# A change to a kernel

A Trainium2 kernel in raw Bass. Each change is traced through the code before it is run; then its result is given, and at the end why.

## The inputs

From the reference program:

~~~python
kernel_name = 'mk_perceiver_d1_seqx_r2_5db698'
~~~

The reference program's inputs, by name, type and shape:

~~~text
x: float32 [8, 128, 512]
ctx_1024: float32 [8, 2048, 512]
mask_BxS2_bk1: bool [8, 2048]
L0_xattn_Wq: float32 [512, 1024]
L0_xattn_Wkv: float32 [512, 2048]
L0_xattn_Wo: float32 [1024, 512]
L0_xattn_bo: float32 [512]
L0_attn_w_cq: float32 [512, 96]
L0_attn_g_qnorm: float32 [96]
L0_attn_w_dq_nope: float32 [96, 512]
L0_attn_w_dq_rope: float32 [96, 1024]
L0_attn_w_ckv: float32 [512, 32]
L0_attn_g_kvnorm: float32 [32]
L0_attn_w_dk_nope: float32 [32, 512]
L0_attn_w_dv: float32 [32, 512]
L0_attn_w_krope: float32 [512, 64]
L0_attn_w_imp: float32 [512, 1]
L0_attn_w_selk: float32 [512, 1536]
L0_attn_w_selv: float32 [512, 512]
L0_attn_w_wink: float32 [512, 1536]
L0_attn_w_winv: float32 [512, 512]
L0_attn_w_gate: float32 [512, 3]
L0_attn_w_proj: float32 [512, 512]
L0_ffn_Wq: float32 [512, 512]
L0_ffn_Wk_c: float32 [512, 128]
L0_ffn_Wv_c: float32 [512, 128]
L0_ffn_Wk: float32 [128, 512]
L0_ffn_Wv: float32 [128, 512]
L0_ffn_Wo: float32 [512, 512]
L0_ffn_W_shared_in: float32 [512, 2048]
L0_ffn_W_shared_out: float32 [1024, 512]
L0_ffn_W1_shared: float32 [512, 2048]
L0_ffn_W2_experts: float32 [8, 1024, 512]
L0_ffn_Wg_gate: float32 [512, 2]
L0_ffn_We_gate: float32 [512, 8]
L0_ffn_group_bias: float32 [2]
L0_ffn_expert_bias: float32 [8]
L0_ffn_norm1_w: float32 [512]
L0_ffn_norm2_w: float32 [512]
~~~

## The kernel

This version passes the check below. Parts that the changes do not touch are left out, as marked.

~~~python
from contextlib import ExitStack
import numpy as np
import concourse.bass as bass
from concourse import mybir
F32 = mybir.dt.float32
F32R = mybir.dt.float32r
I32 = mybir.dt.int32
U8 = mybir.dt.uint8
ALU = mybir.AluOpType
ACT = mybir.ActivationFunctionType
AX = mybir.AxisListType
P = 128
B = 8
D = 512
# ... lines 15 to 21 left out
BLK = 512
# ... lines 23 to 57 left out
def layernorm_(v, c, out, x, stats, col):
# ... lines 59 to 61 left out
    return v.tensor_scalar(out, x, col[:, 0:1], col[:, 3:4], ALU.subtract, ALU.mult)
# ... lines 63 to 66 left out
def stage_queries(nc, x, wq, wkv, ctx_t, ident, q_hi_d, q_lo_d, WKV, C, RAW):
    (W_hi, W_lo), (C_hi, C_lo) = WKV, C
    with ExitStack() as ctx:
        sb = lambda n, s, d=F32: ctx.enter_context(nc.sbuf_tensor("qa_" + n, s, d))
        sem = lambda n: ctx.enter_context(nc.semaphore("qa_" + n))
        QR = 3
        I = sb("ident", [P, P])
# ... lines 74 to 95 left out
        PIECES += [(W_hi[:, k], W_lo[:, k]) for k in range(KC)]
        PIECES += [tuple(flat(c[:, n]) for c in (C_hi, C_lo)) for n in range(2)]
        raw = lambda n: flat(RAW[:, n % 2])
        @block.sync
        def _(sp):
            def load(n):
                if n >= 2:
                    sp.wait_ge(lo_split, n - 1)
                if n < 2:
                    dst = RAW[:, n].rearrange("p k f -> p (k f)").rearrange("p (k f) -> p k f", k=2)
# ... lines 106 to 108 left out
                else:
                    sp.dma_start(RAW[:, n % 2], ctx_t[n - 2 - KC]).then_inc(raw_in[n % 2], 16)
# ... lines 111 to 135 left out
        def _(g):
            for n, (hi, lo) in enumerate(PIECES):
                g.wait_ge(hi_split, n + 1)
                g.tensor_tensor(lo, raw(n), hi.bitcast(F32), ALU.subtract).then_inc(lo_split, 1)
        @block.vector
        def _(v):
            c = Chain(v, vchain, 0, 0)
            for hb in range(2):
# ... lines 144 to 150 left out
                for b in bs:
                    v.tensor_scalar(X[:, b], X[:, b], mom[:, b, 0:1], rs[:, 1, b:b + 1], ALU.subtract, ALU.mult).then_inc(normed, 1)
                for b in bs:
                    v.wait_ge(xt_hi, b + 1)
                    t_ = slice(b * P, (b + 1) * P)
                    v.tensor_tensor(XT_lo[:, :, t_], ps_t[:, b % 2].rearrange("p (k f) -> p k f", k=KC), XT_hi[:, :, t_].bitcast(F32),
                                    ALU.subtract).then_inc(xt_lo, 1)
            for n in range(NQ):
                v.wait_ge(hi_done, n + 1)
                v.tensor_tensor(QL_[:, n % QR, :], ps_q[:, n % 2, :], QH[:, n % QR, :].bitcast(F32), ALU.subtract).then_inc(lo_done, 1)
        @block.scalar
        def _(a):
            def split(n):
                a.wait_ge(raw_in[n % 2], 16 * (n // 2 + 1))
                a.copy(PIECES[n][0], raw(n)).then_inc(hi_split, 1)
            def turned_hi(b):
                a.wait_ge(turned, b + 1)
                a.copy(XT_hi[:, :, b * P:(b + 1) * P], ps_t[:, b % 2].rearrange("p (k f) -> p k f", k=KC)).then_inc(xt_hi, 1)
            split(0)
            split(1)
            for b in range(B):
                turned_hi(b)
            split(2)
            split(3)
            for n in range(NQ):
# ... lines 176 to 178 left out
                a.copy(QH[:, n % QR, :], ps_q[:, n % 2, :]).then_inc(hi_done, 1)
                if n in (0, 2, 4, 6):
                    split(4 + n // 2)
        @block.tensor
        def _(t_):
# ... lines 184 to 193 left out
            for n, (c, t) in enumerate(GROUPS):
# ... lines 195 to 203 left out
def stage_cross(nc, ctx_t, mask, q_hi_d, q_lo_d, o_t, WKV, C, RAW):
    (W_hi, W_lo), (C_hi, C_lo) = WKV, C
    with ExitStack() as ctx:
        sb = lambda n, s, d=F32: ctx.enter_context(nc.sbuf_tensor(n, s, d))
        sem = lambda n: ctx.enter_context(nc.semaphore(n))
# ... lines 209 to 258 left out
        def has_kv(s, last):
            return not (last and s >= SL - BS + KT)
        def has_split(s, last):
            return s % BS >= KT and not (last and s // BS + 2 >= SLB)
# ... lines 263 to 275 left out
        def _(sp):
            sp.dma_start(mask_u8[:], mask).then_inc(mask_in, 16)
            def load(i, m):
                at = i * (M // BLK) + (m // SLB) * (M // BLK) + m % (M // BLK)
                sp.dma_start(RAW[:, m % 2], ctx_t[bass.ds(at, 1)].rearrange("o p k f -> (o p) k f")).then_inc(raw_in[m % 2], 16)
# ... lines 281 to 295 left out
            def body(i, first, last):
                for s in range(SL):
                    S = i * SL + s
                    if s % BS == 0:
                        m = s // BS + 3
                        if not (last and m >= SLB) and not (first and m < 4):
# ... lines 302 to 306 left out
                    if s == SL // 2 and not last:
# ... lines 308 to 317 left out
        def _(g):
# ... lines 319 to 325 left out
            def group_steps(i, s, first):
                for n in after(s % SL, 3):
                    if n >= 0 or not first:
                        g.wait_ge(es_hi, 4 * i + n + 1)
                        g.tensor_tensor(ES_lo[:], ES[:, n % 2], ES_hi[:].bitcast(F32), ALU.subtract).then_inc(es_lo, 1)
# ... lines 331 to 346 left out
            def body(i, first, last):
                for s in range(SL):
                    S = i * SL + s
                    sums(i, s, first)
                    if has_split(s, last):
                        n, k = s // BS, s % BS - KT
                        g.wait_ge(chi_done, KC * (i * SLB + n) + k + 1)
                        g.tensor_tensor(C_lo[:, n % 2, k, :], RAW[:, n % 2, k, :], C_hi[:, n % 2, k, :].bitcast(F32),
                                        ALU.subtract).then_inc(clo_done, 1)
# ... lines 356 to 367 left out
        def _(a):
            def evac_hi(u, par, kind, n):
                a.wait_ge(proj_done, u + 1)
                a.copy(kv_slice(True, kind, n), ps_view(par, kind)).then_inc(kv_hi, 1)
            for u, (kind, n) in enumerate(AHEAD):
                evac_hi(u, u, kind, n)
            def group_steps(i, s, first):
                s %= SL
                for n in after(s, 2):
                    if n >= 0 or not first:
# ... lines 378 to 381 left out
                        a.copy(ES_hi[:], ES[:, n % 2]).then_inc(es_hi, 1)
                for n in after(s, 3):
                    if n >= 0 or not first:
# ... lines 385 to 389 left out
                        for hh in range(2):
                            a.copy(T1[hh * DH:(hh + 1) * DH], o4[0:DH, :, hh, 1, :]).then_inc(o_copied, 1)
                            a.copy(T2[hh * DH:(hh + 1) * DH], o4[DH:P, :, hh, 0, :]).then_inc(o_copied, 1)
            def body(i, first, last):
                for s in range(SL):
                    S = i * SL + s
                    if s and has_kv(s - 1, last) or s == 0 and not first:
# ... lines 397 to 406 left out
                    if has_split(s, last):
# ... lines 408 to 411 left out
                        a.copy(C_hi[:, n % 2, k, :], RAW[:, n % 2, k, :]).then_inc(chi_done, 1)
# ... lines 413 to 417 left out
        def _(v):
# ... lines 419 to 423 left out
            def evac_lo(kv, u, kind, n):
                v.wait_ge(kv_hi, kv + 1)
                v.tensor_tensor(kv_slice(False, kind, n), ps_view(u, kind), kv_slice(True, kind, n).bitcast(F32),
                                ALU.subtract).then_inc(p_free, 1)
            for u, (kind, n) in enumerate(AHEAD):
# ... lines 429 to 451 left out
            def body(i, first, last):
                for s in range(SL):
# ... lines 454 to 459 left out
                    if s and has_kv(s - 1, last) or s == 0 and not first:
# ... lines 461 to 469 left out
            def exp_lo(i, s):
                v.wait_ge(expd, i * SL + s + 1)
                v.tensor_tensor(E2[:, s % 2, :, 1, :], E[:, s % 2].rearrange("p (j q) -> p j q", j=GRP),
                                E2[:, s % 2, :, 0, :].bitcast(F32), ALU.subtract).then_inc(e_lo, 1)
# ... lines 474 to 479 left out
        def _(t):
            def project(kind, n, hf, cb, par):
                m = 0
                for k in range(KC):
                    for w, c in ((W_lo, C_hi), (W_hi, C_lo), (W_hi, C_hi)):
# ... lines 485 to 513 left out
            for u, (kind, n) in enumerate(AHEAD):
# ... lines 515 to 519 left out
            def body(i, first, last):
                for s in range(SL):
                    S = i * SL + s
                    hf, blk, GL, kt = place(s)
                    if s < 2 or has_kv(s - 2, last):
# ... lines 525 to 529 left out
                    for pr in range(2):
                        c = 2 * GL + pr
                        for n, (k_, q_) in enumerate(((K_lo, Q_hi), (K_hi, Q_lo), (K_hi, Q_hi))):
# ... lines 533 to 537 left out
                    if has_kv(s, last):
# ... lines 539 to 553 left out
GK, GV = G4 * QK, G4 * VH
NW = 2 * GK + 2 * GV
def round_weights(wts, RAW, g):
    at, out = 0, []
    for w, n in zip(wts, (GK, GK, GV, GV)):
        out.append((RAW[:, :, at:at + n], w.rearrange("(k p) n -> p k n", p=P)[:, :, bass.ds(g * n, n)]))
        at += n
    return out
def stage_front(nc, x, o_t, x1_d, wts, tables, keep, ROWS, prefetch):
# ... lines 563 to 565 left out
    with ExitStack() as ctx:
        sb = lambda n, s, d=F32: ctx.enter_context(nc.sbuf_tensor("t_" + n, s, d))
        I = sb("ident", [P, P])
# ... lines 569 to 590 left out
        bank = lambda n, w=512, rows=P: ps[0:rows, n * 512:n * 512 + w]
# ... lines 592 to 596 left out
        names = '''const_in wo_split_hi wo_split_lo vchain setup x_biased ot_hi ot_lo
            xo_done x1_done x_normed x_turned xt_hi xt_lo s3_done s3_copied nq_done nq_turned ck_turned nqt_copied
            gate_done gate_shifted gate_expd kr_done'''.split()
# ... lines 600 to 647 left out
        def _(g):
            g.memset(MEAN[:], 1.0 / P).then_inc(setup, 1)
            for b in range(B):
                par = b % 2
                g.wait_ge(ot_hi, b + 1)
                g.tensor_tensor(OT_lo[:, par], flat(OT[:, par]), OT_hi[:, par].bitcast(F32), ALU.subtract).then_inc(ot_lo, 1)
# ... lines 654 to 658 left out
        def _(a):
            def split(b):
                a.wait_ge(loaded[b % 2], 16 * (b // 2 + 1))
                if b >= 2:
                    a.wait_ge(xo_done, b - 1)
                a.copy(OT_hi[:, b % 2], flat(OT[:, b % 2])).then_inc(ot_hi, 1)
            split(0)
            for j in range(4):
                a.wait_ge(wo_in[j], 16)
                a.copy(flat(WO_hi[:, 2 * j:2 * j + 2]), flat(WO_raw[:, 2 * j:2 * j + 2])).then_inc(wo_split_hi, 1)
            split(1)
            for k in STEPS:
                if k + 2 < B:
                    split(k + 2)
                if 0 <= k - 1 < B:
                    b = k - 1
                    a.wait_ge(x_turned, b + 1)
                    a.copy(XT_hi[:, :, b * P:(b + 1) * P], bank(2 + b % 2).rearrange("p (k f) -> p k f", k=KC)).then_inc(xt_hi, 1)
# ... lines 677 to 679 left out
        def _(v):
            c = Chain(v, vchain, 0, 0)
            link = c.link
            for j in range(4):
                v.wait_ge(wo_split_hi, j + 1)
                v.tensor_tensor(flat(WO_lo[:, 2 * j:2 * j + 2]), flat(WO_raw[:, 2 * j:2 * j + 2]),
                                flat(WO_hi[:, 2 * j:2 * j + 2]).bitcast(F32), ALU.subtract).then_inc(wo_split_lo, 1)
            for k in STEPS:
# ... lines 688 to 699 left out
                if 0 <= k - 1 < B:
# ... lines 701 to 703 left out
                    v.tensor_tensor(XT_lo[:, :, s_], bank(2 + b % 2).rearrange("p (k f) -> p k f", k=KC), XT_hi[:, :, s_].bitcast(F32),
                                    ALU.subtract).then_inc(xt_lo, 1)
# ... lines 706 to 712 left out
            for r, s_ in enumerate((slice(0, QL), slice(QL, QL + KVL))):
# ... lines 714 to 717 left out
            for r, s_ in enumerate((slice(0, QL), slice(QL, QL + KVL))):
# ... lines 719 to 723 left out
            v.tensor_tensor(gs[:, 0], bank(6, 3 * B).rearrange("p (b g) -> p b g", b=B), ms[:, 0, 0:B].unsqueeze(2).broadcast_to([P, B, 3]),
                            ALU.subtract).then_inc(gate_shifted, 1)
# ... lines 726 to 742 left out
        def _(t):
            for k in STEPS:
# ... lines 745 to 754 left out
                            mm = t.matmul(bank(b % 2), o[:, b % 2, kk * P:(kk + 1) * P], w[:, kk, :], start=n == 0, stop=n == 23)
                            n += 1
                    mm.then_inc(xo_done, 1)
                if 0 <= k - 1 < B:
                    b = k - 1
                    if b == 0:
                        t.wait_ge(ident_in, 16)
                    t.wait_ge(x_normed, b + 1)
                    if b >= 2:
                        t.wait_ge(xt_lo, b - 1)
                    for kk in range(KC):
                        mm = t.transpose(bank(2 + b % 2)[:, kk * P:(kk + 1) * P], XN[:, b % 2, kk * P:(kk + 1) * P], I[:])
                    mm.then_inc(x_turned, 1)
                if 0 <= k - 2 < B:
                    b = k - 2
                    if b == 0:
                        t.wait_ge(const_in, 16 * NC)
                        t.wait_ge(setup, 1)
                    t.wait_ge(xt_lo, b + 1)
                    if b >= 2:
                        t.wait_ge(s3_copied, b - 1)
                    for kk in range(KC):
                        for n, xt in enumerate((XT_lo, XT_hi)):
                            mm = t.matmul(bank(4 + b % 2, NS), xt[:, kk, b * P:(b + 1) * P].bitcast(F32), WS[:, kk, :],
                                          start=kk == 0 and n == 0, stop=kk == KC - 1 and n == 1)
                    mm.then_inc(s3_done, 1)
            t.wait_ge(s3_copied, B)
            t.matmul(bank(6, 3 * B), MEAN[:], S3[:, :, NS - 3:NS], start=True, stop=True).then_inc(gate_done, 1)
            for n, (o, s_, w) in enumerate(((0, slice(0, QL), QL), (2, slice(QL, QL + KVL), KVL))):
                t.wait_ge(nq_done, n + 1)
                for b in range(B):
                    mm = t.transpose(ps[0:w, o * 512 + b * P:o * 512 + (b + 1) * P], NQ[:, b, s_], I[:])
                mm.then_inc((nq_turned, ck_turned)[n], 1)
def stage_attend(nc, wts, tables, keep, O2, RAW):
    w_dqn, w_dqr, w_dkn, w_dv, w_selk, w_selv, w_wink, w_winv = wts
    ident, rope, causal = tables
    XT_hi, XT_lo, NQT, CKT, KRT, GATE = keep
    with ExitStack() as ctx:
        sb = lambda n, s, d=F32: ctx.enter_context(nc.sbuf_tensor("a_" + n, s, d))
        PARTS = ((0, GK), (GK, 2 * GK), (2 * GK, NW))
        I = sb("ident", [P, P])
        ROPE_T = sb("rope", [P, 2, ROPE])
        CAUSAL = sb("causal", [P, 3, P])
        W_hi = sb("w_hi", [P, KC, NW], F32R)
        W_lo = sb("w_lo", [P, KC, NW], F32R)
        DQK = sb("dqk", [P, GK])
        DQ, DK = DQK[0:QL, :], DQK[QL:QL + KVL, 0:2 * GV]
        K1_, KS_, KW_, Q_ = range(4)
        T4 = sb("t4", [P, B, 4, G4, QK])
        V3 = sb("v3", [P, B, 3, G4, VH])
        QT = sb("qt", [QK, 2, G4, P])
        K3T = sb("k3t", [QK, 2, G4, 3, P])
        S = sb("s", [P, 3, 12, P])
        PT = sb("pt", [P, 12, P])
        R = flat(PT[:]).rearrange("p (a n d) -> p a n d", a=2, n=12)
        mx = sb("mx", [P, 2, 12])
        rec = sb("rec", [P, 2, 12])
        ps = ctx.enter_context(nc.psum_tensor("a_ps", [P, 8 * 512], F32))
        bank = lambda n, w=512, rows=P: ps[0:rows, n * 512:n * 512 + w]
        sem = lambda n: ctx.enter_context(nc.semaphore("a_" + n))
        const_in, w_in, dq_in, w_hi_done, w_lo_done, kr_set = (sem(n) for n in
            ("const_in", "w_in", "dq_in", "w_hi_done", "w_lo_done", "kr_set"))
        vchain = sem("vchain")
        ks_done, kw_done, vv_done, q_done = sem("ks_done"), sem("kw_done"), sem("vv_done"), sem("q_done")
        ks_copied, kw_copied, vv_copied, q_copied, roped = sem("ks_copied"), sem("kw_copied"), sem("vv_copied"), sem("q_copied"), sem("roped")
        ring_done, ring_copied = sem("ring_done"), sem("ring_copied")
        s_done, s_read, s_maxed, s_shifted, s_expd, rec_done, s_scaled, pv_done, o_read = (sem(n) for n in
# ... lines 822 to 827 stand in the diff
        index = {u: n for n, u in enumerate(RING)}
        def copied(eng, g, u):
            eng.wait_ge(ring_copied, len(RING) * g + index[u] + 1)
        def ring_copy(a, g, u):
            kind, b, n = u
            src = bank(4 + index[u] % 3)
            a.wait_ge(ring_done, len(RING) * g + index[u] + 1)
            if kind == "p":
                if b > 0:
                    a.wait_ge(pv_done, B * g + b)
                a.copy(flat(PT[:, 4 * n:4 * n + 4]), src).then_inc(ring_copied, 1)
            else:
                dst = QT[:, b % 2] if n == Q_ else K3T[:, b % 2, :, n, :]
                a.copy(dst, src[0:QK].rearrange("p (h f) -> p h f", h=G4)).then_inc(ring_copied, 1)
        def rounds(eng, body):
            body(0, True, False)
            with eng.Fori(1, NR - 1) as g:
                body(g, False, False)
            body(NR - 1, False, True)
        @block.sync
        def _(sp):
            def load_w(g):
                for dst, src in round_weights((w_selk, w_wink, w_selv, w_winv), RAW, g):
                    sp.dma_start(dst, src).then_inc(w_in, 16)
            def load_dq(g):
                sp.dma_start(DQ[:, 0:GV], w_dqn[:, bass.ds(g * GV, GV)]).then_inc(dq_in, 16)
                sp.dma_start(DQ[:, GV:GK], w_dqr[:, bass.ds(g * 2 * GV, 2 * GV)]).then_inc(dq_in, 16)
                sp.dma_start(DK[:, 0:GV], w_dkn[:, bass.ds(g * GV, GV)]).then_inc(dq_in, 16)
                sp.dma_start(DK[:, GV:], w_dv[:, bass.ds(g * GV, GV)]).then_inc(dq_in, 16)
            load_dq(0)
            for dst, src in ((I[:], ident), (ROPE_T[:], rope), (CAUSAL[:], causal)):
                sp.dma_start(dst, src).then_inc(const_in, 16)
            def body(g, first, last):
                if not last:
                    sp.wait_ge(w_lo_done, 3 * (g + 1))
                    load_w(g + 1)
                    sp.wait_ge(vv_done, B * (g + 1))
                    load_dq(g + 1)
            rounds(sp, body)
        @block.gpsimd
        def _(g_):
            for b in range(B):
                g_.tensor_copy(T4[:, b, K1_, :, NOPE:], KRT[:, b:b + 1, :].broadcast_to([P, G4, ROPE])).then_inc(kr_set, 1)
            def body(g, first, last):
                each = lambda t: t.unsqueeze(2).broadcast_to([P, 12, P])
                for k in range(B + 2):
                    if k >= 2:
                        b = k - 2
                        g_.wait_ge(rec_done, B * g + b + 1)
                        g_.tensor_tensor(S[:, b % 3], S[:, b % 3], each(rec[:, b % 2]), ALU.mult).then_inc(s_scaled, 1)
                    if k < B:
                        g_.wait_ge(s_maxed, B * g + k + 1)
                        g_.tensor_tensor(S[:, k % 3], S[:, k % 3], each(mx[:, k % 2]), ALU.subtract).then_inc(s_shifted, 1)
# ... lines 881 to 892 stand in the diff
                a.wait_ge(kw_done, B * g + b + 1)
                a.copy(T4[:, b, KW_].rearrange("p h d -> p (h d)"), bank(2 + b % 2, GK)).then_inc(kw_copied, 1)
            def body(g, first, last):
                for b in range(B):
                    if first or b >= LAGB:
                        copy_keys(g, b)
                    a.wait_ge(vv_done, B * g + b + 1)
                    vb = bank(4 + b % 2)
# ... lines 901 to 908 stand in the diff
                            ring_copy(a, g, u)
                    if 1 <= k <= B:
# ... lines 911 to 927 stand in the diff
                link = c.link
                for b in range(B):
                    v.wait_ge(q_done, B * g + b + 1)
                    v.tensor_copy(T4[:, b, Q_, :, 0:NOPE], heads(bank(6 + b % 2, GV), G4)).then_inc(q_copied, 1)
                    v.tensor_copy(T4[:, b, Q_, :, NOPE:], heads(bank(6 + b % 2, GK)[:, GV:], G4)).then_inc(q_copied, 1)
                    v.wait_ge(q_copied, 2 * (B * g + b + 1))
                    v.wait_ge(kw_copied, B * g + b + 1)
                    x_ = T4[:, b, KS_:Q_ + 1].rearrange("p t h d -> p (t h) d")[:, :, NOPE:]
                    H_ = ROPE // 2
                    v.tensor_tensor(R[:, 0], x_, ROPE_T[:, 0:1, :].broadcast_to([P, 12, ROPE]), ALU.mult)
# ... lines 938 to 945 stand in the diff
                        v.wait_ge(s_expd, B * g + b + 1)
                        link(v.tensor_reduce(rec[:, b % 2], S[:, b % 3], AX.X, ALU.add))
                        link(v.reciprocal(rec[:, b % 2], rec[:, b % 2]))
                        r4 = rec[:, b % 2].rearrange("p (h i) -> p h i", i=3)
                        v.tensor_tensor(r4, r4, GATE[:, b:b + 1, :].broadcast_to([P, 4, 3]), ALU.mult).then_inc(rec_done, 1)
                    if k < B:
                        b = k
                        v.wait_ge(s_done, B * g + b + 1)
                        v.tensor_tensor(S[:, b % 3].rearrange("p (a i) f -> p a (i f)", a=4),
                                        ps[:, 0:4 * 512].rearrange("p (a f) -> p a f", a=4)[:, :, 0:3 * P],
                                        flat(CAUSAL[:]).unsqueeze(1).broadcast_to([P, 4, 3 * P]), ALU.add).then_inc(s_read, 1)
                        v.wait_ge(s_read, B * g + b + 1)
                        v.tensor_reduce(mx[:, b % 2], S[:, b % 3], AX.X, ALU.max).then_inc(s_maxed, 1)
                    if k >= LAGB:
# ... lines 960 to 965 stand in the diff
        def _(t):
            def dense(out, b, w0, w1):
                n = 0
                for k in range(KC):
                    for x_, w in ((XT_lo, W_hi), (XT_hi, W_lo), (XT_hi, W_hi)):
                        mm = t.matmul(out, x_[:, k, b * P:(b + 1) * P], w[:, k, w0:w1], start=n == 0, stop=n == 3 * KC - 1)
                        n += 1
                return mm
            def keys(g, b):
                if b >= 2:
                    t.wait_ge(ks_copied, B * g + b - 1)
                if isinstance(g, int) and g == 0 and b == 0:
                    t.wait_ge(w_lo_done, 1)
                dense(bank(b % 2, GK), b, 0, GK).then_inc(ks_done, 1)
                if isinstance(g, int) and g == 0 and b == 0:
                    t.wait_ge(w_lo_done, 2)
                if b >= 2:
                    t.wait_ge(kw_copied, B * g + b - 1)
                dense(bank(2 + b % 2, GK), b, GK, 2 * GK).then_inc(kw_done, 1)
            def body(g, first, last):
                for b in range(B):
                    tok = slice(b * P, (b + 1) * P)
                    if first or b >= LAGB:
                        keys(g, b)
                    if b == 0:
                        t.wait_ge(dq_in, 64 * (g + 1))
                    if b >= 2:
                        t.wait_ge(q_copied, 2 * (B * g + b - 1))
                    t.matmul(bank(6 + b % 2, GK), NQT[:, tok], DQ[:], start=True, stop=True).then_inc(q_done, 1)
                    if b >= 2:
                        t.wait_ge(vv_copied, 4 * (B * g + b - 1))
                    if b == 0:
# ... lines 998 to 1012 stand in the diff
                            mm.then_inc(ring_done, 1)
                    if k >= LAGB:
                        b = k - LAGB
                        t.wait_ge(s_scaled, B * g + b + 1)
                        for n in range(3):
                            u = ("p", b, n)
                            ring_free(g, u)
                            for j in range(4):
                                mm = t.transpose(bank(4 + index[u] % 3)[:, j * P:(j + 1) * P], S[:, b % 3, 4 * n + j, :], I[:])
                            mm.then_inc(ring_done, 1)
                    if k < B:
                        copied(t, g, ("turn", k, Q_))
                        if k:
                            t.wait_ge(s_read, B * g + k)
                        for j in range(G4):
                            mm = t.matmul(bank(j, 3 * P), QT[:, k % 2, j, :], K3T[:, k % 2, j].rearrange("p a f -> p (a f)"),
                                          start=True, stop=True)
                        mm.then_inc(s_done, 1)
                    if k >= LAGB:
                        b = k - LAGB
                        copied(t, g, ("p", b, 2))
                        if b:
                            t.wait_ge(o_read, B * g + b)
                        for n in range(12):
                            j, i = divmod(n, 3)
# ... lines 1038 to 1043 stand in the diff
                            t.wait_ge(s_read, B * (g + 1))
                        keys(g + 1, k - B)
                t.wait_ge(s_read, B * (g + 1))
                t.wait_ge(o_read, B * (g + 1))
            def ring_free(g, u):
                n = index[u]
                if n >= 3:
                    copied(t, g, RING[n - 3])
            rounds(t, body)
def stage_project(nc, x1_d, x2_d, w_proj, ident, ROWS, XT_hi, XT_lo):
    with ExitStack() as ctx:
        sb = lambda n, s, d=F32: ctx.enter_context(nc.sbuf_tensor("p_" + n, s, d))
        I = sb("ident", [P, P])
        W_raw = sb("w_raw", [P, KC, D])
        W_hi = sb("w_hi", [P, KC, D], F32R)
        W_lo = sb("w_lo", [P, KC, D], F32R)
        OT_hi = sb("ot_hi", [P, 4, D], F32R)
        OT_lo = sb("ot_lo", [P, 4, D], F32R)
        X1 = sb("x1", [P, B, D])
        X2 = sb("x2", [P, 4, D])
        stats = sb("stats", [P, 6])
        mom = sb("mom", [P, B, 2])
        rs = sb("rs", [P, 3, 2])
        ps = ctx.enter_context(nc.psum_tensor("p_ps", [P, 8 * 512], F32))
        bank = lambda n: ps[:, n * 512:(n + 1) * 512]
        sem = lambda n: ctx.enter_context(nc.semaphore("p_" + n))
        ident_in, w_in, w_hi_done, w_lo_done, vchain = (sem(n) for n in ("ident_in", "w_in", "w_hi_done", "w_lo_done", "vchain"))
        x1_in = [sem(f"x1_in{b}") for b in range(B)]
        x2_out = [sem(f"x2_out{n}") for n in range(4)]
        ot_hi, ot_lo, y_done, x2_done, normed, x_turned, xt_hi, xt_lo = (sem(n) for n in
            ("ot_hi_done", "ot_lo_done", "y_done", "x2_done", "normed", "x_turned", "xt_hi", "xt_lo"))
        block = ctx.enter_context(nc.Block())
        HB = B // 2
        STEPS = range(HB + 2)
        pair = lambda k: range(2 * k, 2 * k + 2) if 0 <= k < HB else ()
        @block.sync
        def _(sp):
            sp.dma_start(I[:], ident).then_inc(ident_in, 16)
            sp.dma_start(W_raw[:], w_proj.rearrange("(k p) n -> p k n", p=P)).then_inc(w_in, 16)
            for b in range(B):
                sp.dma_start(X1[:, b], x1_d[b]).then_inc(x1_in[b], 16)
            for b in range(B):
                sp.wait_ge(x2_done, b + 1)
                sp.dma_start(x2_d[b], X2[:, b % 4]).then_inc(x2_out[b % 4], 16)
            for n in range(4):
                sp.wait_ge(x2_out[n], 16 * B // 4)
        @block.scalar
        def _(a):
            a.wait_ge(w_in, 16)
            a.copy(flat(W_hi[:]), flat(W_raw[:])).then_inc(w_hi_done, 1)
            for k in STEPS:
                for b in pair(k):
                    if b >= 4:
                        a.wait_ge(y_done, b - 3)
                    a.copy(OT_hi[:, b % 4], ROWS[:, b]).then_inc(ot_hi, 1)
                for b in pair(k - 2):
                    a.wait_ge(x_turned, b + 1)
                    a.copy(XT_hi[:, :, b * P:(b + 1) * P], bank(6 + b % 2).rearrange("p (k f) -> p k f", k=KC)).then_inc(xt_hi, 1)
        @block.vector
        def _(v):
            c = Chain(v, vchain, 0, 0)
            v.wait_ge(w_hi_done, 1)
            v.tensor_tensor(flat(W_lo[:]), flat(W_raw[:]), flat(W_hi[:]).bitcast(F32), ALU.subtract).then_inc(w_lo_done, 1)
            for k in STEPS:
                for b in pair(k):
                    v.wait_ge(ot_hi, b + 1)
                    v.tensor_tensor(OT_lo[:, b % 4], ROWS[:, b], OT_hi[:, b % 4].bitcast(F32), ALU.subtract).then_inc(ot_lo, 1)
# ... lines 1111 to 1122 left out
                for b in pair(k - 1):
                    v.tensor_scalar(ROWS[:, b], X2[:, b % 4], mom[:, b, 0:1], rs[:, 1, b % 2:b % 2 + 1], ALU.subtract, ALU.mult
                                    ).then_inc(normed, 1)
                for b in pair(k - 2):
                    v.wait_ge(xt_hi, b + 1)
                    s_ = slice(b * P, (b + 1) * P)
                    v.tensor_tensor(XT_lo[:, :, s_], bank(6 + b % 2).rearrange("p (k f) -> p k f", k=KC), XT_hi[:, :, s_].bitcast(F32),
                                    ALU.subtract).then_inc(xt_lo, 1)
            v.wait_ge(xt_lo, B)
        @block.tensor
        def _(t):
# ... lines 1134 to 1138 left out
            for k in STEPS:
                for b in pair(k - 1):
                    if b == 0:
                        t.wait_ge(w_lo_done, 1)
# ... lines 1143 to 1146 left out
                    for j in range(KC):
                        for o, w in ((OT_lo, W_hi), (OT_hi, W_lo), (OT_hi, W_hi)):
# ... lines 1149 to 1168 left out
def stage_ffn_attend(nc, wts, tables, ROWS, XT_hi, XT_lo, LG, prefetch):
    wq, wk_c, wv_c, wk, wv, wo, wg, we, g_bias, e_bias, norm1 = wts
    ident, rope_t = tables
    with ExitStack() as ctx:
# ... lines 1173 to 1175 left out
        I = sb("ident", [P, P])
# ... lines 1177 to 1182 left out
        RAW = sb("raw", [P, KC, D])
# ... lines 1184 to 1198 left out
        S = (sb("s", [P, H, P])[:], RAW[:].rearrange("p k (h f) -> p (k h) f", f=P), CT[:].rearrange("p a (h f) -> p (a h) f", f=P))
# ... lines 1200 to 1209 left out
        bank = lambda n, w=512: ps[:, n * 512:n * 512 + w]
        names = """const_in wc_in wq_in wkv_in wo_in wc_hi_done wc_lo_done wq_hi_done wq_lo_done swapped k_swapped vchain
            c_done ct_copied two_done multiplied roped v_done v_copied
            s_done maxed s_expd p_turned pt_copied pv_done scaled ot_hi ot_lo y_done y_read xf_done f_turned xt_hi xt_lo
            logits_done lt_copied logits_turned logits_read wg_hi_done wg_lo_done halved summed rec_done prefetched""".split()
        sems = {n: ctx.enter_context(nc.semaphore("g_" + n)) for n in names}
        (const_in, wc_in, wq_in, wkv_in, wo_in, wc_hi_done, wc_lo_done, wq_hi_done, wq_lo_done, swapped, k_swapped, vchain,
         c_done, ct_copied, two_done, multiplied, roped, v_done, v_copied,
# ... lines 1218 to 1220 left out
        UNITS = [(w, c, t) for w in ("q", "k") for c in range(KC) for t in range(2)]
# ... lines 1222 to 1229 left out
        def _(sp):
# ... lines 1231 to 1233 left out
            sp.dma_start(RAW[:], rows(wq)).then_inc(wq_in, 16)
# ... lines 1235 to 1245 left out
            sp.dma_start(RAW[:], rows(wo)).then_inc(wo_in, 16)
# ... lines 1247 to 1249 left out
        def _(g):
# ... lines 1251 to 1253 left out
            for u, (w, c, t) in enumerate(UNITS):
                g.wait_ge(multiplied, 2 * (u + 1))
                dst = (QT if w == "q" else KT_)[:, c, t * HALF:(t + 1) * HALF]
                g.tensor_tensor(dst, R[:, u % 2, 0], R[:, u % 2, 1], ALU.add).then_inc(roped, 1)
            g.wait_ge(wq_hi_done, 2)
            g.tensor_tensor(flat(WQ_lo[:]), flat(RAW[:]), flat(WQ_hi[:]).bitcast(F32), ALU.subtract).then_inc(wq_lo_done, 1)
# ... lines 1260 to 1270 left out
        def _(a):
            a.wait_ge(wc_in, 32)
            a.copy(flat(WC_hi[:]), flat(WC_raw[:])).then_inc(wc_hi_done, 1)
            a.wait_ge(wq_in, 16)
            a.copy(flat(WQ_hi[:]), flat(RAW[:])).then_inc(wq_hi_done, 1)
            for n in range(4):
                a.wait_ge(c_done, n + 1)
                a.copy(CT[:, n // 2, n % 2 * HALF:(n % 2 + 1) * HALF], bank(n)).then_inc(ct_copied, 1)
            a.wait_ge(const_in, 16 * NC)
            a.copy(flat(WG_hi[:]), flat(WG[:])).then_inc(wg_hi_done, 1)
            a.wait_ge(wo_in, 16)
            a.wait_ge(two_done, NU)
            a.copy(flat(WQ_hi[:]), flat(RAW[:])).then_inc(wq_hi_done, 1)
            for k in STEPS:
                if at(k - 2):
                    b = k - 2
                    for n in range(4):
# ... lines 1288 to 1290 left out
                        a.copy(flat(PT[:, 4 * n:4 * n + 4]), bank(5 - n % 2)).then_inc(pt_copied, 1)
# ... lines 1292 to 1300 left out
                for b in VALUES.get(k, ()):
                    a.wait_ge(v_done, b + 1)
                    a.copy(V[:, b], bank(4 + b % 4)).then_inc(v_copied, 1)
                if at(k - 2):
# ... lines 1305 to 1308 left out
                    a.copy(OT_hi[:], bank(6)).then_inc(ot_hi, 1)
                for b in TURNS.get(k, ()):
                    a.wait_ge(f_turned, b + 1)
                    a.copy(XT_hi[:, :, b * P:(b + 1) * P], bank(b % 4).rearrange("p (k f) -> p k f", k=KC)).then_inc(xt_hi, 1)
            for t in range(2):
                a.wait_ge(logits_done, t + 1)
                a.copy(LT[:, t * HALF:(t + 1) * HALF], bank(t)[0:NL]).then_inc(lt_copied, 1)
        @block.vector
        def _(v):
# ... lines 1318 to 1320 left out
            v.tensor_tensor(flat(WC_lo[:]), flat(WC_raw[:]), flat(WC_hi[:]).bitcast(F32), ALU.subtract).then_inc(wc_lo_done, 1)
            v.wait_ge(wq_hi_done, 1)
            v.tensor_tensor(flat(WQ_lo[:]), flat(RAW[:]), flat(WQ_hi[:]).bitcast(F32), ALU.subtract).then_inc(wq_lo_done, 1)
# ... lines 1324 to 1329 left out
            v.tensor_tensor(flat(WG_lo[:]), flat(WG[:]), flat(WG_hi[:]).bitcast(F32), ALU.subtract).then_inc(wg_lo_done, 1)
            for u in range(NU):
                v.wait_ge(two_done, u + 1)
                if u >= 2:
                    v.wait_ge(roped, u - 1)
# ... lines 1335 to 1338 left out
            for k in STEPS:
# ... lines 1340 to 1350 left out
                if at(k - 2):
                    v.wait_ge(ot_hi, k - 1)
                    v.tensor_tensor(OT_lo[:], bank(6), OT_hi[:].bitcast(F32), ALU.subtract).then_inc(ot_lo, 1)
# ... lines 1354 to 1359 left out
                for b in TURNS.get(k, ()):
                    s_ = slice(b * P, (b + 1) * P)
                    v.wait_ge(xt_hi, b + 1)
                    v.tensor_tensor(XT_lo[:, :, s_], bank(b % 4).rearrange("p (k f) -> p k f", k=KC), XT_hi[:, :, s_].bitcast(F32),
                                    ALU.subtract).then_inc(xt_lo, 1)
                if k in NORMS:
# ... lines 1366 to 1371 left out
                    for n, b in enumerate(bs):
# ... lines 1373 to 1379 left out
        def _(t_):
# ... lines 1381 to 1393 left out
            for u, (w, c, t) in enumerate(UNITS):
# ... lines 1395 to 1410 left out
            t_.wait_ge(roped, NU)
# ... lines 1412 to 1478 left out
GP = 4
def hidden_piece(w, RAW, j, q):
    dst = RAW[:, q].rearrange("p (s k f) -> p s k f", s=2, k=KC)
    rows = w.rearrange("(k p) n -> p k n", p=P)
    return [(dst[:, s], rows[:, :, s * HID + j * P:s * HID + (j + 1) * P]) for s in range(2)]
def stage_dense(nc, x2_d, xs_d, bs_d, ms_d, wts, order, norm2, ROWS, XT_hi, XT_lo, META, LG, RAW, out):
    w_in, w_out, w1, w2 = wts
    with ExitStack() as ctx:
        sb = lambda n, s, d=F32: ctx.enter_context(nc.sbuf_tensor("d_" + n, s, d))
        sem = lambda n: ctx.enter_context(nc.semaphore("d_" + n))
        HK = HID // P
        PW = 2 * D
        TH = TOK // 512
        EH = D // 2
        W_hi = sb("w_hi", [P, 2, GP, PW], F32R)
        W_lo = sb("w_lo", [P, 2, GP, PW], F32R)
# ... lines 1495 to 1506 left out
        BEFORE, TOKEN, EDGE, I = (ORDER[:, a:b] for a, b in ((0, P), (P, P + B), (P + B, P + 2 * B + 1), (P + 2 * B + 1, 2 * P + 2 * B + 1)))
# ... lines 1508 to 1510 left out
        G = flat(HS[:])[:, 2 * EPG * EPG * B:][:, 0:30 * B].rearrange("p (n b) -> p n b", b=B)
# ... lines 1512 to 1526 left out
        bank = lambda n: ps[:, n * 512:(n + 1) * 512]
        raw_in = [sem(f"raw_in{q}") for q in range(GP)]
        w_hi_done, w_lo_done = sem("w_hi_done"), sem("w_lo_done")
# ... lines 1530 to 1543 left out
        UNITS = [(p, o) for p in range(EPG) for o in range(2)]
# ... lines 1545 to 1556 left out
        def _(sp):
            def hidden_group(w, G, j):
                for q in range(GP):
                    sp.wait_ge(w_lo_done, GP * (G - 1) + q + 1)
                    for dst, src in hidden_piece(w, RAW, j + q, q):
                        sp.dma_start(dst, src).then_inc(raw_in[q], 16)
            def out_group(w, G):
                rows = w.rearrange("(k p) n -> p k n", p=P)
                for q in range(GP):
                    sp.wait_ge(w_lo_done, GP * (G - 1) + q + 1)
                    sp.dma_start(RAW[:, q].rearrange("p (k f) -> p k f", k=2), rows[:, 2 * q:2 * q + 2, :]).then_inc(raw_in[q], 16)
            def expert_group(u):
                p, o = UNITS[u]
                for q in range(GP):
                    sp.wait_ge(w_lo_done, GP * (u + 4) + q + 1)
                    dst = RAW[:, q].rearrange("p (k g f) -> p k g f", k=2, g=GROUPS_E)
# ... lines 1573 to 1597 left out
        def _(g):
# ... lines 1599 to 1602 left out
            def split(G, r):
                for q in range(GP):
                    g.wait_ge(raw_in[q], raw_value(G))
                    region_free(g, G, q)
                    g.tensor_tensor(W_hi[:, r, q], RAW[:, q], ZERO[:].broadcast_to([P, PW]), ALU.add).then_inc(w_hi_done, 1)
                    g.wait_ge(w_hi_done, GP * G + q + 1)
                    g.tensor_tensor(W_lo[:, r, q], RAW[:, q], W_hi[:, r, q].bitcast(F32), ALU.subtract).then_inc(w_lo_done, 1)
# ... lines 1610 to 1616 left out
            g.wait_ge(w_lo_done, GP)
            for G, r in ((1, A_), (2, B_), (3, A_)):
                split(G, r)
# ... lines 1620 to 1623 left out
            split(4, A_)
            for u in range(len(UNITS)):
                split(5 + u, (B_, A_)[u % 2])
# ... lines 1627 to 1643 left out
        def _(a):
            def branch(n0):
                with a.Fori(0, 2) as i:
                    for q in range(GP):
                        for t in range(TH):
# ... lines 1649 to 1652 left out
                            a.copy(HT_hi[:, bass.ds(GP * i + q, 1), t * 512:(t + 1) * 512].rearrange("p o f -> p (o f)"), HS[:, t]).then_inc(h_hi, 1)
            for q in range(GP):
                a.copy(W_hi[:, A_, q], RAW[:, q]).then_inc(w_hi_done, 1)
# ... lines 1656 to 1658 left out
            for j in range(B):
                a.wait_ge(xs_turned, j + 1)
                a.copy(XT_hi[:, :, j * P:(j + 1) * P], bank(j % 2).rearrange("p (k f) -> p k f", k=KC)).then_inc(xs_hi, 1)
# ... lines 1662 to 1665 left out
            a.copy(HB_hi.rearrange("p k (o f) -> p k o f", o=1), HT_hi[:].rearrange("p k (t f) -> p k t f", f=P)[:, :, bass.ds(edge, 1), :]
                   ).then_inc(hb_done, 1)
        @block.vector
        def _(v):
            c = Chain(v, vchain, 0, 0)
            link = c.link
            def route():
                L = lambda a, n=1: LG[:, a:a + n, :]
                each = lambda ap, n: ap.broadcast_to([P, n, B])
                T = lambda a, n=1: G[:, a:a + n, :]
                gmax, sel0, sel1, emax = T(0), T(1), SEL[:], T(3)
                d, e, ex, rs, p_, cnt = T(4, 6), T(10, EPG), T(14, 6), T(20, 2), T(22, EPG), T(26, EPG)
                over = lambda ap: ap.rearrange("p n b -> p b n")
                link(v.tensor_tensor(gmax, L(0), L(1), ALU.max))
                link(v.tensor_tensor(d[:, 0:2], L(0, 2), each(gmax, 2), ALU.subtract))
# ... lines 1681 to 1687 left out
                v.tensor_tensor(d[:, 2:6], e, each(emax, EPG), ALU.subtract).then_inc(g_shifted, 1)
# ... lines 1689 to 1702 left out
                for n, sel in enumerate((sel0, sel1)):
                    link(v.tensor_tensor(META[:, :, EPG * n:EPG * (n + 1)].rearrange("p b e -> p e b"), cnt, each(sel, EPG), ALU.mult))
            def tile(i, q, t, n):
# ... lines 1706 to 1709 left out
                h_ = (slice(None), bass.ds(GP * i + q, 1) if not isinstance(i, int) else slice(GP * i + q, GP * i + q + 1), slice(t * 512, (t + 1) * 512))
                v.tensor_tensor(HT_lo[h_].rearrange("p o f -> p (o f)"), HS[:, t], HT_hi[h_].bitcast(F32).rearrange("p o f -> p (o f)"),
                                ALU.subtract).then_inc(h_lo, 1)
            def place():
# ... lines 1714 to 1717 left out
                link(v.tensor_tensor(PA[:], TOKEN, rank, ALU.subtract))
                link(v.tensor_tensor(PB[:], rank, PA[:], ALU.subtract))
# ... lines 1720 to 1722 left out
            def steer():
                link(v.tensor_scalar(SIDE[:], EDGE, N0[:], None, ALU.is_ge))
                link(v.tensor_tensor(EDGES[:], SIDE[:, 1:], SIDE[:, 0:B], ALU.subtract))
# ... lines 1726 to 1730 left out
            def slot_weights():
# ... lines 1732 to 1735 left out
                link(v.tensor_tensor(WT[:], w1_, w0, ALU.subtract))
# ... lines 1737 to 1740 left out
            for q in range(GP):
                v.wait_ge(w_hi_done, q + 1)
                v.tensor_tensor(W_lo[:, A_, q], RAW[:, q], W_hi[:, A_, q].bitcast(F32), ALU.subtract).then_inc(w_lo_done, 1)
# ... lines 1744 to 1755 left out
            for b in range(B):
                v.wait_ge(out_done, b + 1)
                v.tensor_tensor(ROWS[:, b], bank(4 + b % 4), ROWS[:, b], ALU.add).then_inc(added, 1)
                for j in range(2 * b, min(2 * b + 2, B)):
                    v.wait_ge(xs_hi, j + 1)
                    v.tensor_tensor(XT_lo[:, :, j * P:(j + 1) * P], bank(j % 2).rearrange("p (k f) -> p k f", k=KC),
                                    XT_hi[:, :, j * P:(j + 1) * P].bitcast(F32), ALU.subtract).then_inc(xs_lo, 1)
# ... lines 1763 to 1790 left out
            for u, (p, o) in enumerate(UNITS):
                last = u == len(UNITS) - 1
                cols = slice(o * EH, (o + 1) * EH)
                for n, j in enumerate(SLOTS):
# ... lines 1795 to 1800 left out
                    if last and j >= H_:
# ... lines 1802 to 1804 left out
                    if last and j == B:
# ... lines 1806 to 1808 left out
        def _(t_):
# ... lines 1810 to 1817 left out
            def branch(n0, G0):
                def turn(i, first):
                    for q in range(GP):
                        t_.wait_ge(w_lo_done, GP * (G0 + i) + q + 1)
                        for t in range(TH):
# ... lines 1823 to 1825 left out
                            for s in range(2):
                                m = 0
                                for k in range(KC):
                                    at = slice((s * KC + k) * P, (s * KC + k + 1) * P)
                                    for w, x_ in ((W_lo, XT_hi), (W_hi, XT_lo), (W_hi, XT_hi)):
# ... lines 1831 to 1844 left out
            t_.wait_ge(w_lo_done, GP * 3)
            for b in range(B):
# ... lines 1847 to 1851 left out
                for k in range(HK):
                    for h, w in ((HT_lo, W_hi), (HT_hi, W_lo), (HT_hi, W_hi)):
# ... lines 1854 to 1869 left out
            for u in range(len(UNITS)):
                r = (B_, A_)[u % 2]
                t_.wait_ge(w_lo_done, GP * (6 + u))
                for n, j in enumerate(SLOTS):
# ... lines 1874 to 1881 left out
                    for k in range(HK):
                        pair = lambda w: w[:, r, k // 2].rearrange("p (k g f) -> p k g f", k=2, g=GROUPS_E)[:, k % 2]
                        if j < B:
                            h_hi_, h_lo_ = (h[:, k, j * P:(j + 1) * P] for h in (HT_hi, HT_lo))
                            w_hi_, w_lo_ = (pair(w)[:, bass.ds(side, 1), :].rearrange("p o f -> p (o f)") for w in (W_hi, W_lo))
                        else:
                            h_hi_, h_lo_ = HB_hi[:, k, :], HB_lo[:, k, :]
                            w_hi_, w_lo_ = (pair(w)[:, 1, :] for w in (W_hi, W_lo))
# ... lines 1890 to 1899 left out
def program(nc, x, ctx_t, mask, ident, rope, causal, rope_t, order, wq, wkv, front, attend, w_proj, ffn, dense, norm2, out):
# ... lines 1901 to 1909 left out
    with ExitStack() as ctx:
# ... lines 1911 to 1913 left out
        RAW = sb("raw", [P, 2, KC, BLK])
        stage_queries(nc, x, wq, wkv, ctx_t, ident, q_hi, q_lo, WKV, C, RAW)
        stage_cross(nc, ctx_t, mask, q_hi, q_lo, o_t, WKV, C, RAW)
# ... lines 1917 to 1943 left out
def tables():
# ... lines 1945 to 1949 left out
    pairs = lambda a, b: np.tile(np.stack([a, b], 2).reshape(P, HF).T, (P // HF, 1))
# ... lines 1951 to 1954 left out
    order = np.concatenate([np.triu(np.ones((P, P)), 1), np.arange(TOK).reshape(B, P).T,
# ... lines 1956 to 1977 left out
~~~

## The check

Each version is built for the chip and then run in the instruction-level simulator with its race detector on. The run must end, and the outputs must be finite and agree with the reference within bounds. A version can fail by a data race, a semaphore race, a deadlock, NaN or inf, wrong values, a read of memory that it has not written, or a refusal by the build. The simulator fills memory that was never written with NaN and refuses most reads of bytes that still belong to an earlier tile.

## Change 1, to the kernel above

~~~diff
--- before.py
+++ after.py
@@ -822,6 +822,7 @@
             ("s_done", "s_read", "s_maxed", "s_shifted", "s_expd", "rec_done", "s_scaled", "pv_done", "o_read"))
         block = ctx.enter_context(nc.Block())
         LAGB = 3
+        SPLIT_AT = {2: 0, 4: 1, 6: 2}
         STEPS = range(B + LAGB)
         RING = [u for k in STEPS for u in ([("turn", k, T) for T in range(4)] if k < B else []) +
                 ([("p", k - LAGB, n) for n in range(3)] if k >= LAGB else [])]
@@ -881,12 +882,13 @@
             rounds(g_, body)
         @block.scalar
         def _(a):
-            def split(n):
-                if not isinstance(n, int) or n > 1:
+            def split(n, m):
+                c0, c1 = PARTS[m]
+                if m == 0 and (not isinstance(n, int) or n > 1):
                     a.wait_ge(w_in, 64 * (n - 1))
-                for c0, c1 in PARTS:
-                    a.copy(W_hi[:, :, c0:c1], RAW[:, :, c0:c1]).then_inc(w_hi_done, 1)
-            split(1)
+                a.copy(W_hi[:, :, c0:c1], RAW[:, :, c0:c1]).then_inc(w_hi_done, 1)
+            for m in range(3):
+                split(1, m)
             def copy_keys(g, b):
                 a.wait_ge(ks_done, B * g + b + 1)
                 a.copy(T4[:, b, KS_].rearrange("p h d -> p (h d)"), bank(b % 2, GK)).then_inc(ks_copied, 1)
@@ -901,8 +903,6 @@
                     for n, at in ((1, 0), (2, GV), (0, 3 * GV)):
                         a.copy(V3[:, b, n], heads(vb[:, at:at + GV], G4)).then_inc(vv_copied, 1)
                     a.copy(T4[:, b, K1_, :, 0:NOPE], heads(vb[:, 2 * GV:3 * GV], G4)).then_inc(vv_copied, 1)
-                if not last:
-                    split(g + 2)
                 for k in STEPS:
                     for u in RING:
                         if u[1] == (k if u[0] == "turn" else k - LAGB):
@@ -911,17 +911,20 @@
                         b = k - 1
                         a.wait_ge(s_shifted, B * g + b + 1)
                         a.activation(flat(S[:, b % 3]), flat(S[:, b % 3]), ACT.Exp, scale=QK ** -0.5).then_inc(s_expd, 1)
+                    if k in SPLIT_AT and not last:
+                        split(g + 2, SPLIT_AT[k])
                     if k >= B and not last:
                         copy_keys(g + 1, k - B)
             rounds(a, body)
         @block.vector
         def _(v):
-            def split(n):
-                for m, (c0, c1) in enumerate(PARTS):
-                    v.wait_ge(w_hi_done, 3 * (n - 1) + m + 1)
-                    v.tensor_tensor(W_lo[:, :, c0:c1], RAW[:, :, c0:c1], W_hi[:, :, c0:c1].bitcast(F32), ALU.subtract
-                                    ).then_inc(w_lo_done, 1)
-            split(1)
+            def split(n, m):
+                c0, c1 = PARTS[m]
+                v.wait_ge(w_hi_done, 3 * (n - 1) + m + 1)
+                v.tensor_tensor(W_lo[:, :, c0:c1], RAW[:, :, c0:c1], W_hi[:, :, c0:c1].bitcast(F32), ALU.subtract
+                                ).then_inc(w_lo_done, 1)
+            for m in range(3):
+                split(1, m)
             v.wait_ge(const_in, 48)
             def body(g, first, last):
                 c = Chain(v, vchain, g, 3 * B)
@@ -938,8 +941,6 @@
                     link(v.tensor_tensor(R[:, 1], x_, ROPE_T[:, 1:2, :].broadcast_to([P, 12, ROPE]), ALU.mult))
                     v.tensor_tensor(x_[:, :, 0:H_], R[:, 0, :, 0:H_], R[:, 1, :, H_:], ALU.add)
                     v.tensor_tensor(x_[:, :, H_:], R[:, 0, :, H_:], R[:, 1, :, 0:H_], ALU.add).then_inc(roped, 1)
-                if not last:
-                    split(g + 2)
                 for k in STEPS:
                     if 0 <= k - 2 < B:
                         b = k - 2
@@ -960,6 +961,8 @@
                         b = k - LAGB
                         v.wait_ge(pv_done, B * g + b + 1)
                         v.tensor_copy(O2[:, b, bass.ds(g * P, P)], bank(7, P)).then_inc(o_read, 1)
+                    if k in SPLIT_AT and not last:
+                        split(g + 2, SPLIT_AT[k])
                 c.end()
             rounds(v, body)
         @block.tensor
@@ -998,15 +1001,18 @@
                         t.wait_ge(w_lo_done, 3 * (g + 1))
                     dense(bank(4 + b % 2, 2 * GV), b, 2 * GK, NW)
                     t.matmul(bank(4 + b % 2)[:, 2 * GV:], CKT[:, tok], DK[:], start=True, stop=True).then_inc(vv_done, 1)
-                t.wait_ge(vv_copied, 4 * B * (g + 1))
-                t.wait_ge(roped, B * (g + 1))
                 if first:
                     t.wait_ge(const_in, 48)
                     t.wait_ge(kr_set, B)
                 for k in STEPS:
                     if k < B:
+                        t.wait_ge(roped, B * g + k + 1)
                         for T in range(4):
                             u = ("turn", k, T)
+                            if k == 0 and T == 0:
+                                t.wait_ge(vv_copied, 4 * (B * g + B - 1))
+                            if k == 0 and T == 1:
+                                t.wait_ge(vv_copied, 4 * B * (g + 1))
                             ring_free(g, u)
                             for j in range(G4):
                                 mm = t.transpose(bank(4 + index[u] % 3, 512, QK)[:, j * P:(j + 1) * P], T4[:, k, T, j, :], I[:])
@@ -1038,6 +1044,8 @@
                             mm = t.matmul(bank(7, P)[j * VH:(j + 1) * VH], V3[:, b, i, j, :], PT[:, n, :],
                                           start=i == 0, stop=i == 2, skip_group_check=True)
                         mm.then_inc(pv_done, 1)
+                    if k == B - 1:
+                        t.wait_ge(q_copied, 2 * B * (g + 1))
                     if k >= B and not last:
                         if k == B:
                             t.wait_ge(w_lo_done, 3 * (g + 2))
~~~

### Trace

1. The diff, hunk by hunk.
- `SPLIT_AT = {2: 0, 4: 1, 6: 2}`: a build-time table from step k to weight part m.
- Scalar `split(n, m)`: one part of W_hi per call. The wait on `w_in` remains only for m == 0. The opening call becomes a loop over three parts.
- Scalar: `split(g + 2)` before the steps is removed, and parts are called at k = 2, 4, 6 after the Exp.
- Vector: the same division for W_lo, with its call moved to the end of steps 2, 4, 6.
- Tensor: the waits `vv_copied 4 * B * (g + 1)` and `roped B * (g + 1)` before the steps are removed. New are `roped B * g + k + 1` per step, `vv_copied 4 * (B * g + B - 1)` at k 0, T 0, and `vv_copied 4 * B * (g + 1)` at k 0, T 1. PSUM banks 4 to 6 are concerned.
- Tensor: `q_copied 2 * B * (g + 1)` is added at k == 7, after the PV matmuls.

2. Can m = 1 or 2 read RAW before it has landed? For g = 0, n = 2, m = 0 waits `64 * (n - 1)` = 64, which is the four DMAs of `load_w(1)`. Parts 1 and 2 come later on the same scalar queue. The next `load_w` is behind `w_lo_done, 3 * (g + 1)`, 6 in body 1, which is only reached after all three parts of split(2). For g = 1, n = 3, the wait is 128. In the last round neither engine splits. RAW is covered for both readers, since the vector part waits `3 * (n - 1) + m + 1`: 4, 5, 6 for n = 2.

3. Is W_hi or W_lo overwritten while round g still reads it? Scalar reaches the steps after `vv_done, B * g + b + 1` for b = 7. That increment sits on the CKT matmul issued after the last `dense`, and the Trainium skill (TensorE page) states that matmuls complete in program order. Vector writes W_lo after `w_hi_done`, hence later still. Round g+1 first reads in `keys(g + 1, 0)` at k = 8, behind `w_lo_done, 3 * (g + 2)`. That order stands.

4. Could the split inside the steps deadlock? At k = 2 vector waits for scalar's part 0. Before it, scalar does the turn copies of k = 2 and Exp of b = 1, which needs `s_shifted` 2, from gpsimd k = 1, from `s_maxed` 2 at vector k = 1. Vector's own k = 2 work needs `s_expd` 1 and `s_done` 3, the latter after the turn copies of k = 2. No dependence leads back to vector's split. At k = 4 vector first needs `pv_done` 2; scalar's p copies for b = 1 precede its split. At k = 6 scalar needs `s_shifted` 6, from gpsimd k = 5, whose `rec_done` 4 comes from vector k = 5. The loads for part 0 were released by split(g + 1), already complete. No cycle appears, and all three parts precede k = 8.

5. `c = Chain(v, vchain, g, 3 * B)`: links per round are one per b in rope and two per b in the steps, 24 in all. The moved split contains no link, so the count is unaffected.

6. Now the removed tensor waits. Does the per-step `roped` protect T4? For step k the transposes read T4[:, k, T]. `roped` B*g+k+1 follows vector's q copies and rope for b = k, and vector waited `kw_copied`, which follows the KS copy on scalar's FIFO queue. The K1 nope part for b = 0 is covered by `vv_copied` 28 in round 0, and the rest by 32 at T 1. T4 is sound.

7. Which banks do the first turns write, and who last read them? RING starts ("turn",0,0..3), indices 0 to 3, so `4 + index[u] % 3` gives banks 4, 5, 6, 4.
- Index 0, bank 4: last held V results for b = 6 (`bank(4 + b % 2)`). `vv_copied` 28 covers b = 0 to 6. Closed.
- Index 1, bank 5: V for b = 7; `vv_copied` 32. Closed.
- Index 2, bank 6: last held queries for b = 6, written by `t.matmul(bank(6 + b % 2, GK), NQT[:, tok], DQ[:], ...)` and read by vector's two `v.tensor_copy(T4[:, b, Q_, ...], heads(bank(6 + b % 2, ...` with `q_copied` increments.
- Index 3, bank 4 again: `ring_free` waits for RING[0].

8. What makes tensor wait for the b = 6 query copies before index 2? `ring_free` has `if n >= 3`, so index 2 waits for nothing. In the projection loop at b = 7 the wait is `q_copied, 2 * (B * g + b - 1)`: 12 in round 0, covering b = 0 to 5. The b = 6 copies bring 13 and 14, which that wait does not require. `roped` at k = 0 asks for 1, met after b = 0. The removed `roped, B * (g + 1)` asked for 8, which implied `q_copied` 16.

9. Might `vv_copied` 32 imply it indirectly? Scalar's projection loop waits `ks_done`, `kw_done` and `vv_done`, all from tensor. The printed scalar lines contain no wait on a vector semaphore there. Vector, by contrast, waits on `kw_copied`: the dependence runs the other way. So scalar may finish b = 7 while vector is still roping b = 5, with b = 6 in bank 6 unread. The tensor wait on `w_lo_done` at b = 0 is older still.

10. So the transposes for T = 2, k = 0 write bank 6, partitions 0 to 95, while vector's read of the same bytes for b = 6 is unordered with them. The Trainium skill's PSUM page says TensorE writing and VectorE reading one bank and quadrant at once is a collision, and asks for semaphore guards per bank. The new `q_copied, 2 * B * (g + 1)` stands at k == 7, far after that write. In usual timing vector copies b = 6 soon after `q_done`, with a whole b = 7 of dense matmuls between, so values would probably survive; the ordering is still absent.

11. Remaining places. Bank 7: PV first writes at k = 3, after `s_scaled` 1, which descends from `rec_done` in vector's steps, past all q copies. Banks 0 to 3 for the scores at k = 0: keys of b = 6, 7 were copied on scalar before `vv_copied` 32. PT, which R aliases, is written by scalar only after tensor's p transposes, behind `s_scaled`; vector's rope is done by then. Step 1's bank 6 use (index 5) waits only for RING[2] through scalar, so it shares the hole but comes later. Next round's bank 6 and 7 queries follow s_read and o_read.

12. Weighing: W staging, T4, banks 4, 5, 7 and the semaphore counts hold. The one fault is bank 6 at ("turn", 0, 2), present on every schedule as a missing edge, from round 0 on. The forecast is that the race detector reports vector's read of bank 6 for b = 6 against tensor's transpose. Doubt remains only if the detector credits actual timing.

Verdict before the run: it fails with a data race (chance of passing: 13 in 100).

### Result

The version failed with a data race.

~~~text
PsumBankConflict: PSUM bank conflict (core 0): PE WRITE(a_ps) and the earlier DVE READ(a_ps) both use PSUM bank 6, partitions 0-31, and nothing orders them: the earlier instruction is DVE instruction #2016 and engine PE is only synchronized with DVE instructions through #2010.
Prior Instruction I-21236 : DVE TensorCopy out=[dt.float32@a_t4_set+10400:[[12288, 128], [96, 4], [1, 64]]] in=[dt.float32@a_ps_set+3200:[[4096, 128], [1, 256]]]  update:S[a_q_copied]++1
Current Instruction I-22210 :  PE Matmult out=[dt.float32@a_ps_set+3072:[[4096, 96], [1, 128]]] in=[dt.float32@a_ident_set:[[128, 128], [1, 128]], dt.float32@a_t4_set+768:[[12288, 128], [1, 96]]] start_tensor_calc=True stop_tensor_calc=True is_transpose=True tile_size=(128, 128) tile_position=(0, 0) 
~~~

## Trying a fix

Steps 7 to 10 found this fault. Output offset 3072 is bank 6 and T4 offset 768 is KW_ of b = 0, so the transpose is ("turn", 0, 2). DVE #2016, reading from 3200 and writing T4 offset 10400, is the second query copy of b = 6.

~~~diff
--- before.py
+++ after.py
@@ -1012,4 +1012,6 @@
                             if k == 0 and T == 0:
                                 t.wait_ge(vv_copied, 4 * (B * g + B - 1))
+                            if k == 0 and T == 2:
+                                t.wait_ge(q_copied, 2 * (B * g + B - 1))
                             if k == 0 and T == 1:
                                 t.wait_ge(vv_copied, 4 * B * (g + 1))
~~~

In round 0 the wait asks for 14, both copies of b = 0 to 6, before bank 6 is turned into; index 5 inherits the order through RING[2]. Copies 15 and 16 follow the counted ones on the vector queue, so the count does not race. Those copies need only projections and key copies already issued, so no cycle arises. Bank 7 stays behind s_scaled. The remaining risk is a hidden fault in the staged splits, which looks small. Chance of passing: 91 in 100.

The patched version passed the check.

The run confirms that the wait for 14 closes the bank 6 hole and that the checker finds no second fault behind it; the patched version was not run on a chip. The patch cures the fault. It gives up the overlap of the third turn of step 0 with the b = 6 query copies, and the staged splits and per-step `roped` waits stay. The same wait would also serve before T 1, holding that turn back too.

## Why change 1 failed

The rule, from the message and the Trainium skill's PSUM page: accesses of two engines to one PSUM bank and quadrant need an ordering, even where they share no byte, as in the reported pair. Before the change `t.wait_ge(roped, B * (g + 1))` gave it, since vector ropes b = 7 after every query copy. On a chip the missing edge is real too: the PSUM page gives an error and wrong reads if the accesses overlap. Whether they would overlap in time is not run.

The trace in hindsight. The trace's forecast was right. Steps 7 to 9 decided it and hold: ring index 2 falls in bank 6, no wait covers the b = 6 copies, and scalar's chain does not imply them. The message confirms step 10's missing ordering on bank 6; step 10's "same bytes" holds for the step's transposes against the two query copies, though the reported pair shares none. It also settles step 12's doubt for the checker: the missing edge alone was enough. Step 10's "values would probably survive" is a timing guess, not run. Step 11's further bank 6 use, index 5, is covered in the patched version, being later on the same queue, and the pass agrees with its finding that bank 7 is already ordered, since the patched version leaves the `q_copied` wait at k == 7 where it was. No deciding step rested on left-out lines; step 10's partitions 0 to 95 take `QK` as 96, which the message shows but the printed lines do not.

To carry over. When a whole-stage wait is narrowed to a per-step wait, list every buffer and PSUM bank the old value covered by implication, and for each one that is reused find the ordering, direct or through other waits, that covers the last accesses of the other engines to it.
